# A change to a kernel

A Trainium2 kernel in raw Bass. Each change is traced through the code before it is run; then its result is given, and at the end why.

## The kernel

This version passes the check below. Parts that the changes do not touch are left out, as marked.

~~~python
from contextlib import ExitStack
import concourse.bass as bass
from concourse import mybir
ALU = mybir.AluOpType
ACT = mybir.ActivationFunctionType
AX = mybir.AxisListType.X
F32 = mybir.dt.float32
F32R = mybir.dt.float32r
BF16 = mybir.dt.bfloat16
I32 = mybir.dt.int32
U32 = mybir.dt.uint32
P = 128
BANK = 512
XS_RING = 10
# ... lines 15 to 22 left out
def build(nc, x, x_t, ctx_t, wk, wv, wq_t, wo, bo, w_router, w_expert, w_shared_in, w_shared_out, out):
    B, N, D = x.shape
    KD = D // P
    INNER = wk.shape[2]
    PAIRS = INNER // P
    M = ctx_t.shape[2] // B
    H = 2 * PAIRS
    HM = H * M
    HALF = HM // 2
    HH = H // 2
    KEYS = [min(P, HM - c) for c in range(0, HM, P)]
    KC = len(KEYS)
    SCALE = float(INNER // H) ** -0.5
    TB = N // P
    T = B * TB
    E = w_expert.shape[0]
    EW = w_expert.shape[2]
    NR = w_router.shape[1]
    SJ = w_shared_out.shape[0] // P
    SHID = SJ * P
    G4 = 4
    GT = G4 * P
    SG = 2
    ST = SG * P
    NG = T // SG
    NG_FIRST = 5
    TG = T // G4
# ... lines 50 to 65 stand in the diff
            return ctx.enter_context(nc.sbuf_tensor(name, shape, dt))
        def psum(name, shape):
# ... lines 68 to 73 left out
        with ExitStack() as early:
# ... lines 75 to 84 left out
            ws_raw = early_sb("ws_raw", [P, KD * 2 * SHID + SJ * D])
            g_low = early_sb("g_low", [P, B, KD, HM], F32R)
            filler = early_sb("filler", [P, D])
        low = sb("low", [P, KD * T * P + SJ * D], F32R)
        hs = sb("hs", [P, 2, 2, SJ, ST], F32R)
# ... lines 90 to 98 stand in the diff
        stats = sb("stats", [P, T, 6])
        moments1 = sb("moments1", [P, T, 2])
# ... lines 101 to 114 left out
        srec = sb("srec", [P, 2, H])
        probs = sb("probs", [P, 2, HM])
# ... lines 117 to 123 stand in the diff
        oh = sb("oh", [P, 2, R8, E])
        slot = sb("slot", [P, R8, E])
        slots = sb("slots", [P, 2, R8, E])
        top1 = sb("top1", [P, R8])
        top2 = sb("top2", [P, R8])
        pick = sb("pick", [P, R8])
        picked = sb("picked", [P, T, E], BF16)
        picked_before = sb("picked_before", [P, E], BF16)
        earlier = sb("earlier", [P, P], BF16)
# ... lines 133 to 139 left out
        counts = sb("counts", [1, E])
# ... lines 141 to 157 left out
        quad = psum("quad", [P, 2, 2, BANK])
        turned = psum("turned", [P, 2, BANK])
# ... lines 160 to 165 stand in the diff
        x2t_low = low[:, 0:KD * T * P].rearrange("p (k c) -> p k c", k=KD)
        wso_low = low[:, KD * T * P:].rearrange("p (j d) -> p j d", j=SJ)
        x2t, wr, wsi, wso = (x2t_high, x2t_low), (wr_high, wr_low), (wsi_high, wsi_low), (wso_high, wso_low)
# ... lines 169 to 172 left out
        for c in range(0, NI + SJ * D, SPLIT):
# ... lines 174 to 177 left out
        ws_slices.insert(0, tuple(w[:, :, :].rearrange("p k n -> p (k n)") for w in (wr_sb, wr_high, wr_low)))
# ... lines 179 to 197 left out
        names = """kv_w_in wv_in wq_in wo_in bo_in wr_in ws_in we_in rows_filled filler_set blocks_cleared
            ident_cleared ident_set kt_in_ps kt_set vt_in_ps vt_set g_in_ps g_high_set g_set vo_in_ps vo_set bo_set
            dve_link pool_link consts_set
# ... lines 201 to 208 stand in the diff
        S = {n: sem(n) for n in names}
        x_in = [sem(f"x_in{c}") for c in range(T // G4)]
        scattered = [[sem(f"scattered{g}_{c}") for c in range(2)] for g in range(TG)]
        xt_in = [sem(f"xt_in{c}") for c in range(TG)]
        xs_in = [sem(f"xs_in{c}") for c in range(XS_RING)]
        ys_sent = [sem(f"ys_sent{c}") for c in range(YS_RING)]
        results_in = [[sem(f"{c}_in{q}") for c in ("first", "second")] for q in range(T // G4)]
        def g_ps(n):
            return quad[:, min(n, 1), :, :] if n < 2 * KD - 1 else result[:, :, :]
        def vt_ps(j):
            return (turned if j < 2 else result)[:, j % 2, 0:B * M]
        def vo_ps(n):
            return (turned[:, 0, 0:D], turned[:, 1, 0:D], result[:, 0, 0:D])[n % 3]
        def shared_bank(n):
            m, last = n - NG_FIRST * SJ, (ET - 1) % 2
            if m < 0:
                return quad[:, n % 4 // 2, n % 2, :]
            return (turned[:, 1 - last, :], turned[:, last, :], quad[:, 0, 1 - last, :], quad[:, 0, last, :],
                    quad[:, 1, last, :], quad[:, 1, 1 - last, :])[m % 6]
        def out_bank(t):
            return turned[:, t % 2, :] if t >= T - SG else result[:, t % 2, :]
# ... lines 230 to 234 left out
        def _(sp):
            sp.dma_start(wk_sb[:, :, :], wk).then_inc(S["kv_w_in"], 16)
            sp.dma_start(wqt_sb[:, :, :], wq_t).then_inc(S["wq_in"], 16)
            sp.dma_start(wv_sb[:, :, :], wv).then_inc(S["wv_in"], 16)
            def load_xt(c):
                sp.dma_start(rows0[:, c * G4:(c + 1) * G4, 0:D], x_t[:, c * G4:(c + 1) * G4, :]).then_inc(xt_in[c], 16)
            load_xt(0)
            sp.dma_start(wo_sb[:, :, :], wo).then_inc(S["wo_in"], 16)
            sp.wait_ge(S["bo_cleared"], 1)
            sp.dma_start(bo_rows[0:M, :], bo.unsqueeze(0).to_broadcast([M, D])).then_inc(S["bo_in"], 16)
            for c in range(1, T // G4):
# ... lines 246 to 252 stand in the diff
            const_rows = xs_dram[CONST0:, :].rearrange("(n p) d -> p n d", p=P)
            sp.dma_start(const_rows[:, :, 0:D], filler[:, :].unsqueeze(1).to_broadcast([P, CONST_BLOCKS, D])).then_inc(S["rows_filled"], 16)
            sp.dma_start(const_rows[:, :, D:XW], spare[:, :, :]).then_inc(S["rows_filled"], 16)
            sp.wait_ge(S["pads_known"], 1)
            for e0 in range(0, E, 4):
                rows_after = [sp.value_load(pad_row[0:1, e:e + 1], min_val=0, max_val=CONST0) for e in range(e0, e0 + 4)]
                for e, row in zip(range(e0, e0 + 4), rows_after):
                    block_row = CONST0 + (E - 1 + e) * P
                    sp.dma_start(xs_dram[bass.ds(row, P), :], xs_dram[block_row:block_row + P, :]).then_inc(S["padded"], 16)
            def row_of(t):
                return sp.value_load(tile_row[0:1, t:t + 1], min_val=0, max_val=CONST0 + (E - 2) * P)
            def load(t, row):
                sp.dma_start(xs[:, t % XS_RING, :], xs_dram[bass.ds(row, P), :]).then_inc(xs_in[t % XS_RING], 16)
            sp.wait_ge(S["experts_set"], 2)
            ahead = [row_of(t) for t in range(4)]
            for g in range(TG):
                for c in range(2):
                    sp.wait_ge(scattered[g][c], 16 * G4)
            sp.wait_ge(S["padded"], 16 * E)
            for t in range(ET):
                if t >= XS_RING:
                    sp.wait_ge(S["xst_in_ps"], t - XS_RING + 1)
                    sp.wait_ge(S["kept"], t - XS_RING + 1)
# ... lines 276 to 278 left out
            for slot in range(YS_RING):
                sp.wait_ge(ys_sent[slot], 16 * len(range(slot, ET, YS_RING)))
            for q in range(T // G4):
                for c, buf in enumerate((first, second)):
                    sp.dma_start(buf[:, q * G4:(q + 1) * G4, :],
# ... lines 284 to 286 left out
            for q in range(TG - 1):
                sp.wait_ge(S["combined"], q + 1)
                b, tb = q * G4 // TB, q * G4 % TB
                sp.dma_start(out_rows[:, b, tb:tb + G4, :], x_all[:, q * G4:(q + 1) * G4, :]).then_inc(S["out_stored"], 16)
            sp.wait_ge(S["combined"], TG)
            last_stores = ((T - 4, 2), (T - 2, 1), (T - 1, 1))
            for t, size in last_stores:
                sp.wait_ge(S["shared_added"], t + size)
                b, tb = t // TB, t % TB
                sp.dma_start(out_rows[:, b, tb:tb + size, :], x_all[:, t:t + size, :]).then_inc(S["out_stored"], 16)
            sp.wait_ge(S["out_stored"], 16 * (TG - 1 + len(last_stores)))
        @block.gpsimd
        def _(pool):
# ... lines 300 to 306 left out
            pool.memset(ident[:, :], 0.0).then_inc(S["ident_cleared"], 1)
            pool.memset(bo_rows[:, :], 0.0).then_inc(S["bo_cleared"], 1)
            pool.memset(filler[:, :], 0.0).then_inc(S["filler_set"], 1)
            linked(pool.memset(spare[:, :, :], 0.0))
            pool.iota(spare[:, :, 0].bitcast(I32), pattern=[[P, CONST_BLOCKS]], base=2 * T * P, channel_multiplier=1).then_inc(S["filler_set"], 1)
# ... lines 312 to 317 stand in the diff
            linked(pool.iota(rows0[:, :, D].bitcast(I32), pattern=[[1, T]], base=0, channel_multiplier=T))
            linked(pool.iota(rank_first[:, :], pattern=[[-1, E]], base=E, channel_multiplier=0,
# ... lines 320 to 333 left out
            pool.affine_select(out=earlier[:, :], in_=earlier[:, :], compare_op=ALU.is_gt, fill=0.0, base=0,
                               pattern=[[1, P]], channel_multiplier=-1).then_inc(S["consts_set"], 1)
# ... lines 336 to 339 left out
            def rstd(t):
                pool.wait_ge(S["var2_set"], t + 1)
                pool.tensor_tensor(rstd2[:, t:t + 1], var2[:, t:t + 1], exponent[:, :], ALU.pow).then_inc(S["rstd2_set"], 1)
                pool.wait_ge(S["rstd2_set"], t + 1)
                pool.tensor_tensor(offset2[:, t:t + 1], minus_mean[:, t:t + 1], rstd2[:, t:t + 1],
                                   ALU.mult).then_inc(S["offset2_set"], 1)
# ... lines 346 to 370 left out
            def stamp_first(r):
                batch = slice(r * R8, (r + 1) * R8)
                pool.wait_ge(S["weights_set"], 2 * (r + 1))
                pool.tensor_copy(rows0[:, batch, D + 1], w12[:, 0, batch]).then_inc(S["stamped"], 1)
                pool.wait_ge(S["pos_set"], r + 1)
                pool.wait_ge(S["stamped"], 5 * r + 1)
            def stamp_second(g):
                group = slice(g * G4, (g + 1) * G4)
                pool.wait_ge(scattered[g][0], 16 * G4)
                pool.iota(rows0[:, group, D].bitcast(I32), pattern=[[1, G4]], base=T * P + g * G4,
                          channel_multiplier=T).then_inc(S["stamped"], 1)
                pool.tensor_copy(rows0[:, group, D + 1], w12[:, 1, group]).then_inc(S["stamped"], 1)
                r, h = g * G4 // R8, g % (R8 // G4)
                pool.wait_ge(S["stamped"], 5 * r + 1 + 2 * (h + 1))
            def scatter(g, c, part=range(G4)):
                for t in range(g * G4 + part[0], g * G4 + part[-1] + 1):
                    pool.indirect_dma_start(xs_dram, bass.IndirectOffsetOnAxis(pos[:, c, t:t + 1], 0),
                                            rows0[:, t, :], None).then_inc(scattered[g][c], 16)
            def step(t):
                if t + 4 < T:
# ... lines 391 to 402 stand in the diff
                    rstd_first(2 + t // G4, 2 * G4 + t - 1, 2 * G4 + t + 3)
# ... lines 404 to 412 stand in the diff
            scatter(1, 1)
            stamp_first(1)
            scatter(2, 0)
            scatter(3, 0)
            stamp_second(2)
            scatter(2, 1)
            stamp_second(3)
            scatter(3, 1)
# ... lines 421 to 425 left out
        def _(pe):
            mm, transpose = nc.tensor.matmul, nc.tensor.transpose
            def kv_t(w, ps_of, ready):
                for j in range(PAIRS):
                    for k in range(KD):
                        last = mm(ps_of(j), w[:, k, j * P:(j + 1) * P], ctx_sb[:, k, :],
                                  start=(k == 0), stop=(k == KD - 1))
                    last.then_inc(ready, 1)
            def fold_q(n):
# ... lines 435 to 439 left out
                for j in range(PAIRS):
                    c = (j % 2) * 2 * M
                    last = mm(g_ps(n)[:, j // 2, c:c + 2 * M], wqt_sb[:, j, k * P:(k + 1) * P],
                              kt_sb[:, j, b, :, :].rearrange("p a m -> p (a m)"), start=True, stop=True)
                last.then_inc(S["g_in_ps"], 1)
            def fold_o(b, slices=range(KC)):
                for c in slices:
# ... lines 447 to 452 left out
                    for j in pairs:
                        last = mm(vo_ps(n)[0:KEYS[c], :], vt_sb[:, j, b, c * P:c * P + KEYS[c]], wo_sb[:, j, :],
                                  start=(j == pairs[0]), stop=(j == pairs[-1]))
                    last.then_inc(S["vo_in_ps"], 1)
            def scores(t):
                pe.wait_ge(S["xt_set"], t + 1)
                if t >= 2:
                    pe.wait_ge(S["shifted"], t - 1)
                for half in range(2):
                    for k in range(KD):
                        for a, b in PASSES:
                            last = mm(quad[:, t % 2, half, 0:HALF], xt[a][:, t % 2, k, :],
                                      gk[b][:, t // TB, k, half * HALF:(half + 1) * HALF],
                                      start=(k == 0 and (a, b) == PASSES[0]), stop=(k == KD - 1 and (a, b) == PASSES[-1]))
                last.then_inc(S["scores_in_ps"], 1)
            def turn_probs(t):
                pe.wait_ge(S["probs_set"], t + 1)
                if t >= 1:
                    pe.wait_ge(S["pt_set"], t)
                for c in range(KC):
                    last = transpose(turned_flat[0:KEYS[c], c * P:(c + 1) * P], probs[:, t % 2, c * P:c * P + KEYS[c]], ident[:, :])
                last.then_inc(S["pt_in_ps"], 1)
            def attend(t):
                pe.wait_ge(S["pt_set"], t + 1)
                if t >= 1:
                    pe.wait_ge(S["x2_set"], t)
                for c in range(KC):
                    last = mm(result_x, pt_sb[0:KEYS[c], c, :], vo_sb[0:KEYS[c], t // TB, c, :],
                              start=(c == 0), stop=(c == KC - 1))
                last.then_inc(S["attn_in_ps"], 1)
            def turn_xn2(t):
                pe.wait_ge(S["xn2_set"], t + 1)
                if t >= 1:
                    pe.wait_ge(S["x2t_low_set"], t)
                for k in range(KD):
                    last = transpose(result[:, 1, k * P:(k + 1) * P], rows0[:, t, k * P:(k + 1) * P], ident[:, :])
                last.then_inc(S["xn2t_in_ps"], 1)
            pe.wait_ge(S["warm_set"], 1)
            for n in range(WARM):
                mm(result[:, 1, 0:P], warm_sb[:, :], warm_sb[:, :], start=True, stop=True)
            pe.wait_ge(S["kv_w_in"], 32)
            kv_t(wk_sb, lambda j: quad[:, j // 2, j % 2, 0:B * M], S["kt_in_ps"])
# ... lines 495 to 511 left out
            pe.wait_ge(S["g_set"], B * KD)
            fold_o(1)
# ... lines 514 to 529 stand in the diff
                if r >= 1:
                    pe.wait_ge(S["before_set"], r)
                out3 = at.rearrange("p (t e) -> p t e", e=E)
                mm(at, earlier[:, :], picked[:, r * R8:(r + 1) * R8, :].rearrange("p t e -> p (t e)"), start=True, stop=False)
                if r >= 1:
                    mm(out3, ones[:, :], picked_before[:, :].unsqueeze(1).to_broadcast([P, R8, E]), start=False, stop=False)
                for n in range(R8 - 1):
                    later = R8 - 1 - n
                    last = mm(out3[:, n + 1:, :], ones[:, :], picked[:, r * R8 + n, :].unsqueeze(1).to_broadcast([P, later, E]),
                              start=False, stop=(n == R8 - 2))
                last.then_inc(S["ranks_in_ps"], 1)
            def count(at):
                r = TR - 1
                pe.wait_ge(S["picked_set"], r + 1)
                pe.wait_ge(S["before_set"], r)
# ... lines 545 to 582 stand in the diff
                for j in slices:
                    n = g * SJ + j
                    m, last_tile = n - NG_FIRST * SJ, ET - 1
                    if 4 <= n and m < 0:
                        pe.wait_ge(S["hp_set"], n - 3)
                    if 0 <= m < 2:
                        pe.wait_ge(S["xst_set"], last_tile + m)
                    if 2 <= m < 4:
                        pe.wait_ge(S["eh_set"], last_tile + m - 2)
                    if 4 <= m < 6:
                        pe.wait_ge(S["eht_set"], ET)
                    if 6 <= m:
                        pe.wait_ge(S["hp_set"], n - 5)
                    for half in range(2):
                        c = half * SHID + j * P
                        for k in range(KD):
                            for a, b in PASSES:
                                last = mm(shared_bank(n)[:, half * ST:(half + 1) * ST], wsi[a][:, k, c:c + P],
                                          x2t[b][:, k, g * ST:(g + 1) * ST],
                                          start=(k == 0 and (a, b) == PASSES[0]), stop=(k == KD - 1 and (a, b) == PASSES[-1]))
                    last.then_inc(S["shared_in_ps"], 1)
            def shared_out(g):
                pe.wait_ge(S["hs_set"], (g + 1) * SJ)
                for t in range(SG):
                    n = g * SG + t
                    if 2 <= n < T - SG:
                        pe.wait_ge(S["shared_added"], n - 1)
                    for j in range(SJ):
                        for a, b in PASSES:
                            last = mm(out_bank(n)[:, 0:D], hs[:, g % 2, a, j, t * P:(t + 1) * P], wso[b][:, j, :],
                                      start=(j == 0 and (a, b) == PASSES[0]), stop=(j == SJ - 1 and (a, b) == PASSES[-1]))
# ... lines 614 to 638 stand in the diff
            def weights_at(t):
                return pe.value_load(expert_off[0:1, t:t + 1], min_val=0, max_val=(E - 1) * EW)
            def turn_xs(t):
                pe.wait_ge(xs_in[t % XS_RING], (t // XS_RING + 1) * 16)
                for k in range(KD):
                    last = transpose(turned[:, t % 2, k * P:(k + 1) * P], xs[:, t % XS_RING, k * P:(k + 1) * P], ident[:, :])
                last.then_inc(S["xst_in_ps"], 1)
            def expert_in(t, off):
                pe.wait_ge(S["xst_set"], t + 1)
                for k in range(KD):
                    last = mm(quad[:, 0, t % 2, 0:2 * P], xst[:, t % 2, k, :], we_flat[:, bass.ds(off + k * 2 * P, 2 * P)],
                              start=(k == 0), stop=(k == KD - 1))
                last.then_inc(S["gu_in_ps"], 1)
            def turn_h(t):
                pe.wait_ge(S["eh_set"], t + 1)
                transpose(quad[:, 1, t % 2, 0:P], eh[:, t % 2, :], ident[:, :]).then_inc(S["eht_in_ps"], 1)
            def expert_out(t, off):
# ... lines 656 to 658 left out
                mm(result[:, t % 2, 0:D], eht[:, t % 2, :], we_flat[:, bass.ds(off + KD * 2 * P, D)],
                   start=True, stop=True).then_inc(S["y_in_ps"], 1)
            pe.wait_ge(S["experts_set"], 2)
# ... lines 662 to 668 left out
            pe.wait_ge(S["shared_added"], NG_FIRST * SG)
# ... lines 670 to 687 left out
        def _(act):
            copy = nc.scalar.copy
# ... lines 690 to 706 left out
            def xt_out(t):
# ... lines 708 to 711 left out
                copy(xt_high[:, t % 2, :, :].rearrange("p k c -> p (k c)"), rows0[:, t, 0:D]).then_inc(S["xt_high_set"], 1)
            def vo_out(n):
                act.wait_ge(S["vo_in_ps"], n + 1)
                b, c = n // KC, n % KC
                copy(vo_sb[0:KEYS[c], b, c, :], vo_ps(n)[0:KEYS[c], :]).then_inc(S["vo_set"], 1)
            def exps(t):
                act.wait_ge(S["shifted"], t + 1)
# ... lines 719 to 739 left out
            def pt_out(t):
                act.wait_ge(S["pt_in_ps"], t + 1)
                copy(pt_sb[:, 0:KC - 1, :].rearrange("p c k -> p (c k)"), turned[:, 0, :])
                copy(pt_sb[0:KEYS[-1], KC - 1, :], turned[0:KEYS[-1], 1, 0:P]).then_inc(S["pt_set"], 1)
            def xn2t_out(t):
                act.wait_ge(S["xn2t_in_ps"], t + 1)
                copy(x2t_high[:, :, bass.ds(t * P, P)],
                     result[:, 1, 0:KD * P].rearrange("p (k c) -> p k c", k=KD)).then_inc(S["xn2t_set"], 1)
            def apply2(t):
# ... lines 749 to 759 stand in the diff
                                     scale=0.5).then_inc(S["side_set"], 1)
            def load_expert_weights(n):
                if n == 0:
                    act.wait_ge(S["scores_in_ps"], T)
                    act.wait_ge(S["ws_split"], len(ws_slices))
                    act.wait_ge(S["rows_filled"], 32)
                share = slice(n * (E // WE_PARTS), (n + 1) * (E // WE_PARTS))
                act.dma_start(we_sb[:, share, :], w_expert.rearrange("e p n -> p e n")[:, share, :]).then_inc(S["we_in"], 16)
            def step(t):
                pt_out(t)
                if t + 2 < T:
# ... lines 771 to 787 stand in the diff
                    for n in SPLITS[t]:
                        split_high(n)
            def split_high(n):
                raw, high, _ = ws_slices[n]
                if n == 0:
# ... lines 793 to 800 stand in the diff
                    act.wait_ge(S["hp_set"], n - 1)
                nc.scalar.activation(sg[:, n % 2, :], shared_bank(n)[:, 0:ST], ACT.Silu).then_inc(S["silu_set"], 1)
            def hs_high(n):
                g, j = n // SJ, n % SJ
                act.wait_ge(S["hp_set"], n + 1)
                if g >= 2:
                    act.wait_ge(S["down_in_ps"], (g - 1) * SG)
                copy(hs[:, g % 2, HIGH, j, :], hp[:, n % 2, :]).then_inc(S["hs_high_set"], 1)
# ... lines 809 to 830 stand in the diff
                act.wait_ge(S["xst_in_ps"], t + 1)
                if t >= 2:
                    act.wait_ge(S["gu_in_ps"], t - 1)
                copy(xst[:, t % 2, :, :].rearrange("p k c -> p (k c)"), turned[:, t % 2, 0:D]).then_inc(S["xst_set"], 1)
            def expert_silu(t):
# ... lines 836 to 838 left out
                nc.scalar.activation(esg[:, t % 2, :], quad[:, 0, t % 2, 0:P], ACT.Silu).then_inc(S["esg_set"], 1)
            def y_out(t):
# ... lines 841 to 844 left out
                nc.scalar.activation(ys[:, t % YS_RING, :], result[:, t % 2, 0:D], ACT.Copy,
# ... lines 846 to 851 left out
            for t in range(ET):
# ... lines 853 to 857 left out
                if t == ET - 2:
                    shared_silu(NG_FIRST * SJ)
# ... lines 860 to 863 left out
        def _(dve):
# ... lines 865 to 875 left out
            for j in range(PAIRS):
                dve.wait_ge(S["kt_in_ps"], j + 1)
                for a in range(2):
                    q = slice(a * P // 2, (a + 1) * P // 2)
                    v.tensor_copy(kt_sb[q, j, :, a, :],
                                  quad[q, j // 2, j % 2, 0:B * M].rearrange("p (b m) -> p b m", b=B)).then_inc(S["kt_set"], 1)
# ... lines 882 to 916 left out
            def shift(t):
# ... lines 918 to 921 left out
                v.tensor_tensor(probs[:, par, :].rearrange("p (a h m) -> p a h m", a=2, h=HH),
                                quad[:, par, :, 0:HALF].rearrange("p a (h m) -> p a h m", h=HH),
                                smax[:, par, :].rearrange("p (a h) -> p a h", a=2).unsqueeze(3).to_broadcast([P, 2, HH, M]),
                                ALU.subtract).then_inc(S["shifted"], 1)
# ... lines 926 to 950 left out
            def residual(t):
                dve.wait_ge(S["attn_in_ps"], t + 1)
                v.tensor_tensor(x_all[:, t, :], result_x, x_all[:, t, :], ALU.add).then_inc(S["x2_set"], 1)
            def norm2_stats(t):
                dve.wait_ge(S["x2_set"], t + 1)
                v.bn_stats(stats2[:, :], x_all[:, t, :]).then_inc(S["stats2_set"], 1)
# ... lines 957 to 963 left out
            def x2t_rest(t):
                dve.wait_ge(S["xn2t_set"], t + 1)
# ... lines 966 to 975 stand in the diff
                return slice(r * R8, (r + 1) * R8)
            def best_of(l, top):
                linked(v.tensor_reduce(top, l, AX, ALU.max))
                linked(v.tensor_tensor(eq[:, :, :], l, te(top), ALU.is_equal))
                marked(v.tensor_tensor(eq[:, :, :], eq[:, :, :], rank_first[:, :].unsqueeze(1).to_broadcast([P, R8, E]), ALU.mult))
            def first_of_best(c):
                wait_marked()
                linked(v.tensor_reduce(pick[:, :], eq[:, :, :], AX, ALU.max))
                linked(v.tensor_tensor(oh[:, c, :, :], eq[:, :, :], te(pick[:, :]), ALU.is_equal))
# ... lines 985 to 991 stand in the diff
                marked(v.scalar_tensor_tensor(lg2[:, :, :], oh[:, 0, :, :], MASKED, lg[:, batch(r), 0:E], ALU.mult, ALU.add))
# ... lines 993 to 995 left out
            def choose_second(r):
                first_of_best(1)
                v.tensor_tensor(picked[:, batch(r), :], oh[:, 0, :, :], oh[:, 1, :, :], ALU.add).then_inc(S["picked_set"], 1)
                v.tensor_tensor(gap[:, batch(r)], top2[:, :], top1[:, :], ALU.subtract).then_inc(S["gaps_set"], 1)
            def count_before(r):
                dve.wait_ge(S["picked_set"], r + 1)
                with nc.allow_low_precision(reason="counts up to 16 are exact in bfloat16"):
                    v.tensor_reduce(picked_before[:, :], picked[:, batch(r), :].rearrange("p t e -> p e t"), AX,
                                    ALU.add).then_inc(S["before_set"], 1)
            def weights(r):
                dve.wait_ge(S["side_set"], r + 1)
                v.tensor_scalar(w12[:, 0, batch(r)], side[:, batch(r)], -0.5, 0.5, ALU.mult, ALU.add).then_inc(S["weights_set"], 1)
                v.tensor_scalar(w12[:, 1, batch(r)], side[:, batch(r)], 0.5, 0.5, ALU.mult, ALU.add).then_inc(S["weights_set"], 1)
            def add_regions(r, at):
                dve.wait_ge(S["ranks_in_ps"], r + 1)
                v.tensor_tensor(slot[:, :, :], at.rearrange("p (t e) -> p t e", e=E),
                                region_row[:, :].unsqueeze(1).to_broadcast([P, R8, E]), ALU.add).then_inc(S["ranked"], 1)
            def positions(r):
                dve.wait_ge(S["ranked"], r + 1)
# ... lines 1015 to 1042 stand in the diff
                    sums(t + 2)
                if second:
# ... lines 1045 to 1056 stand in the diff
                    norm1_var(2 * G4 + t - 1, 2 * G4 + t + 3, norm1_stats(2 * G4 + t + 1, 2 * G4 + t + 3))
            def hs_product(n):
                dve.wait_ge(S["silu_set"], n + 1)
                if n >= 2:
                    dve.wait_ge(S["hs_high_set"], n - 1)
                    dve.wait_ge(S["hs_set"], n - 1)
                v.tensor_tensor(hp[:, n % 2, :], sg[:, n % 2, :], shared_bank(n)[:, ST:2 * ST],
                                ALU.mult).then_inc(S["hp_set"], 1)
            def hs_rest(n):
                g, j = n // SJ, n % SJ
# ... lines 1067 to 1071 left out
            def shared_h(n):
                hs_product(n)
                hs_rest(n - 1)
            def add_shared(t):
                dve.wait_ge(S["down_in_ps"], t + 1)
                v.scalar_tensor_tensor(x_all[:, t, :], out_bank(t)[:, 0:D], sgate[:, t:t + 1],
# ... lines 1078 to 1108 stand in the diff
            marked(v.tensor_tensor(steps[:, :, 0:T], counts[:, :].unsqueeze(2).to_broadcast([1, E, T]),
                                   step_rows[:, :].unsqueeze(1).to_broadcast([1, E, T]), ALU.is_gt))
            shared_h(9)
# ... lines 1112 to 1115 left out
            shared_h(10)
            wait_marked()
            linked(v.tensor_reduce(tiles_until[:, :], steps[:, :, :], AX, ALU.add))
            shared_h(11)
# ... lines 1120 to 1123 left out
            shared_h(12)
            wait_marked()
            marked(v.tensor_reduce(ewf[:, :], past[:, :, :], AX, ALU.add))
            shared_h(13)
            wait_marked()
            marked(v.tensor_tensor(past[:, :, :], past[:, :, :], skip[:, :].unsqueeze(1).to_broadcast([1, ET, E]), ALU.mult))
            shared_h(14)
            wait_marked()
            linked(v.tensor_scalar(ewf[:, :], ewf[:, :], float(E - 1), float(EW), ALU.min, ALU.mult))
            v.tensor_copy(expert_off[:, :], ewf[:, :]).then_inc(S["experts_set"], 1)
            marked(v.tensor_reduce(rowf[:, :], past[:, :, :], AX, ALU.add))
            shared_h(15)
            wait_marked()
            v.tensor_tensor(tile_row[:, :], rowf[:, :], tile_first[:, :], ALU.add).then_inc(S["experts_set"], 1)
# ... lines 1138 to 1150 left out
            def expert_h(t):
# ... lines 1152 to 1154 left out
                v.tensor_tensor(eh[:, t % 2, :], esg[:, t % 2, :], quad[:, 0, t % 2, P:2 * P], ALU.mult).then_inc(S["eh_set"], 1)
            def eht_out(t):
# ... lines 1157 to 1159 left out
                v.tensor_copy(eht[:, t % 2, :], quad[:, 1, t % 2, 0:P]).then_inc(S["eht_set"], 1)
# ... lines 1161 to 1171 left out
            def add_choices(q):
# ... lines 1173 to 1179 left out
                v.tensor_tensor(x_all[:, group, :], x_all[:, group, :], second[:, group, :], ALU.add).then_inc(S["combined"], 1)
# ... lines 1181 to 1197 left out
            dve.wait_ge(S["combined"], TG)
            for t in range(T - 4, T):
                add_shared(t)
def kernel(**inputs):
# ... lines 1202 to 1206 left out
    B, N, D = x.shape
    M = c.shape[1]
    gate, up, down = a["L0_ffn_We_gate"], a["L0_ffn_We_up"], a["L0_ffn_We_down"]
    E, HID, _ = gate.shape
    KD = D // P
# ... lines 1212 to 1239 left out
~~~

## The check

Each version is built for the chip and then run in the instruction-level simulator with its race detector on. The run must end, and the outputs must be finite and agree with the reference within bounds. A version can fail by a data race, a semaphore race, a deadlock, NaN or inf, wrong values, a read of memory that it has not written, or a refusal by the build. The simulator fills memory that was never written with NaN and refuses most reads of bytes that still belong to an earlier tile. The race detector takes semaphore waits and drains, with what follows from them, as order. Queue order serves between TensorE's matmuls and transposes, except in the row-tile case below; on another engine it does not order a compute instruction's write after an earlier compute instruction's read, whatever the distance. It also counts as data races, when nothing orders them, two engines on one PSUM bank and 32-partition quadrant, reads included; two matmuls from different row tiles of one tiling mode into one bank and quadrant; and two Pool instructions in which different Q7 cores both read or both write the same 16 partitions, the cores being counted from each operand's start partition. A wait on an engine's compute instruction covers its earlier compute instructions. Most reads of SBUF or PSUM bytes last written under another tensor's name are refused, padding included.

## Change 1, to the kernel above

~~~diff
--- before.py
+++ after.py
@@ -50,16 +50,14 @@
     R8 = 8
     TR = T // R8
     ET = 2 * T + E - 1
-    SCORE_W = NR + 1
     XW = D + 4
     REGION = T * P + P
     CONST0 = E * REGION
     CONST_BLOCKS = 2 * E - 1
     xs_dram = nc.dram_tensor("tokens_by_expert", (CONST0 + CONST_BLOCKS * P, XW), F32, kind="Internal").ap()
     results_dram = nc.dram_tensor("results", ((2 * T + CONST_BLOCKS) * P, D), F32, kind="Internal").ap()
-    LOGITS_AT = (6, 10)
-    TURNED_AT = (7, 11)
-    RANKS_AT = T - 2
+    ROUTE_AT = R8 + 2
+    LOGIT_W = 18
     WARM = 56
     with ExitStack() as ctx:
         def sb(name, shape, dt=F32):
@@ -90,9 +88,9 @@
         wsi_low = sb("wsi_low", [P, KD, 2 * SHID], F32R)
         expert_bufs = sb("expert_bufs", [P, B * KD * HM + B * KC * D])
         we_sb = sb("we_sb", [P, E, EW])
-        wr_sb = sb("wr_sb", [P, KD, NR])
-        wr_high = sb("wr_high", [P, KD, NR], F32R)
-        wr_low = sb("wr_low", [P, KD, NR], F32R)
+        wr_sb = sb("wr_sb", [P, KD, LOGIT_W])
+        wr_high = sb("wr_high", [P, KD, LOGIT_W], F32R)
+        wr_low = sb("wr_low", [P, KD, LOGIT_W], F32R)
         wsi_high = sb("wsi_high", [P, KD, 2 * SHID], F32R)
         wso_high = sb("wso_high", [P, SJ, D], F32R)
         ident = sb("ident", [P, P])
@@ -117,7 +115,6 @@
         pt_sb = sb("pt_sb", [P, KC, P])
         sg = sb("sg", [P, 2, ST])
         hp = sb("hp", [P, 2, ST])
-        lt_sb = sb("lt", [NR, GT])
         lg = sb("lg", [P, T, NR])
         lg2 = sb("lg2", [P, R8, E])
         eq = sb("eq", [P, R8, E])
@@ -160,6 +157,9 @@
         result = psum("result", [P, 2, BANK])
         turned_flat = turned[:, :, :].rearrange("p a n -> p (a n)")
         result_x = result[:, 0, 0:D]
+        logits_ps = turned[:, 1, P:P + T * LOGIT_W].rearrange("p (t n) -> p t n", t=T)
+        ranks_ps = result[:, 1, D:D + R8 * E]
+        counts_ps = result[:, 1, D + R8 * E:D + R8 * E + E]
         vt_sb = vt_all[:, :].rearrange("p (j b c) -> p j b c", j=PAIRS, b=B)
         we_flat = we_sb[:, :, :].rearrange("p e n -> p (e n)")
         second = we_flat[:, 0:T * D].rearrange("p (t d) -> p t d", t=T)
@@ -201,8 +201,8 @@
             var1_set rstd1_set wq_mean_set wq_set xt_high_set xt_set scores_in_ps max_found shifted exps_set summed recip_set probs_set
             pt_in_ps pt_set attn_in_ps x2_set stats2_set moments2_set var2_set rstd2_set offset2_set
             xn2_set xn2t_in_ps xn2t_set
-            lt_in_ps lt_set logits_in_ps lg_set picked_set before_set ranks_in_ps ranked gaps_set side_set weights_set
-            pos_set tgate_set counted pads_known padded experts_set stamped bo_cleared
+            logits_in_ps lg_set picked_set before_set ranks_in_ps ranked gaps_set side_set weights_set
+            pos_set tgate_set counted pads_known padded experts_set stamped bo_cleared wr_cleared
             ws_high_set ws_split x2t_low_set shared_in_ps silu_set hp_set hs_high_set hs_set down_in_ps shared_added
             xst_in_ps xst_set gu_in_ps esg_set eh_set eht_in_ps eht_set y_in_ps ys_set kept
             first_added combined out_stored warm_set""".split()
@@ -246,7 +246,8 @@
                 b, tb = c * G4 // TB, c * G4 % TB
                 sp.dma_start(x_all[:, c * G4:(c + 1) * G4, :], rows(x)[:, b, tb:tb + G4, :]).then_inc(x_in[c], 16)
                 load_xt(c)
-            sp.dma_start(wr_sb[:, :, :], w_router.rearrange("(k p) n -> p k n", p=P)).then_inc(S["wr_in"], 16)
+            sp.wait_ge(S["wr_cleared"], 1)
+            sp.dma_start(wr_sb[:, :, 0:NR], w_router.rearrange("(k p) n -> p k n", p=P)).then_inc(S["wr_in"], 16)
             sp.dma_start(ws_raw[:, 0:NI].rearrange("p (k n) -> p k n", k=KD), w_shared_in.rearrange("(k p) n -> p k n", p=P)).then_inc(S["ws_in"], 16)
             sp.dma_start(ws_raw[:, NI:].rearrange("p (j n) -> p j n", j=SJ), w_shared_out.rearrange("(j p) n -> p j n", p=P)).then_inc(S["ws_in"], 16)
             sp.wait_ge(S["filler_set"], 2)
@@ -312,6 +313,7 @@
             pool.wait_ge(S["ident_cleared"], 1)
             pool.affine_select(out=ident[:, :], in_=ident[:, :], compare_op=ALU.not_equal, fill=1.0, base=0,
                                pattern=[[-1, P]], channel_multiplier=1).then_inc(S["ident_set"], 1)
+            pool.memset(wr_sb[:, :, :], 0.0).then_inc(S["wr_cleared"], 1)
             pool.memset(vt_all[:, :], 0.0).then_inc(S["blocks_cleared"], 1)
             linked(pool.memset(exponent[:, :], RSQRT))
             linked(pool.memset(rows0[:, :, D:XW], 0.0))
@@ -391,12 +393,6 @@
                     xt_rest(t + 4)
                 if t + 2 < T:
                     normalize(t + 2, t % 2)
-                if t == T - 1:
-                    pool.wait_ge(S["rows_filled"], 32)
-                    stamp_first(0)
-                    scatter(0, 0, range(0, 3))
-                if t == T:
-                    scatter(0, 0, range(3, G4))
                 if 1 <= t:
                     rstd(t - 1)
                 if t in (1, 5):
@@ -404,9 +400,18 @@
                 if t < SPLIT_STEPS:
                     for n in SPLITS[t]:
                         split_low(n)
-            for t in range(T + 1):
+            for t in range(T - 2):
                 step(t)
-            scatter(1, 0)
+            pool.wait_ge(S["rows_filled"], 32)
+            stamp_first(0)
+            scatter(0, 0, range(0, 2))
+            rstd(T - 3)
+            scatter(0, 0, range(2, G4))
+            scatter(1, 0, range(0, 1))
+            rstd(T - 2)
+            scatter(1, 0, range(1, 3))
+            rstd(T - 1)
+            scatter(1, 0, range(3, G4))
             stamp_second(0)
             scatter(0, 1)
             stamp_second(1)
@@ -514,16 +519,12 @@
             scores(2)
             pe.wait_ge(S["vo_set"], B * (KC - 1))
             pe.wait_ge(S["bo_set"], B)
-            def logits(g, bank):
+            def logits(t):
+                pe.wait_ge(S["x2t_low_set"], t + 1)
                 for k in range(KD):
                     for a, b in PASSES:
-                        last = mm(bank[0:NR, :], wr[a][:, k, :], x2t[b][:, k, g * GT:(g + 1) * GT],
+                        last = mm(logits_ps[:, t, :], x2t[a][:, k, t * P:(t + 1) * P], wr[b][:, k, :],
                                   start=(k == 0 and (a, b) == PASSES[0]), stop=(k == KD - 1 and (a, b) == PASSES[-1]))
-                last.then_inc(S["lt_in_ps"], 1)
-            def turn_logits(g, bank):
-                pe.wait_ge(S["lt_set"], g + 1)
-                for n in range(G4):
-                    last = transpose(bank[:, n * SCORE_W:n * SCORE_W + NR], lt_sb[:, n * P:(n + 1) * P], ident[0:NR, 0:NR])
                 last.then_inc(S["logits_in_ps"], 1)
             def ranks(r, at):
                 pe.wait_ge(S["picked_set"], r + 1)
@@ -545,38 +546,28 @@
                 mm(at, ones[:, :], picked_before[:, :], start=True, stop=False)
                 for n in range(R8):
                     mm(at, ones[:, :], picked[:, r * R8 + n, :], start=False, stop=(n == R8 - 1))
-            result_1 = result[:, 1, :]
             def step(t):
                 turn_probs(t)
                 if t + 3 < T:
                     scores(t + 3)
-                if t in LOGITS_AT or t in TURNED_AT:
-                    pe.wait_ge(S["x2t_low_set"], t - 2)
-                if t == 6:
+                if t == 3:
                     pe.wait_ge(S["ws_split"], 1)
-                if t in LOGITS_AT:
-                    logits(LOGITS_AT.index(t), result_1)
-                if t in TURNED_AT:
-                    turn_logits(TURNED_AT.index(t), result_1)
+                if t == ROUTE_AT:
+                    logits(t - 3)
                 if t == T - 3:
                     pe.wait_ge(S["ws_split"], len(ws_slices))
                     pe.wait_ge(S["shifted"], T - 1)
                     shared_in(0, (0,))
+                    pe.wait_ge(S["consts_set"], 1)
+                    ranks(0, ranks_ps)
                 if t == T - 2:
                     shared_in(0, (1,))
                 if t == T - 1:
                     pe.wait_ge(S["shifted"], T)
-                    pe.wait_ge(S["x2t_low_set"], T - G4)
-                    logits(2, quad[:, 1, 0, :])
+                    shared_in(0, (2,))
                 attend(t)
-                if t in LOGITS_AT:
-                    pe.wait_ge(S["lt_set"], LOGITS_AT.index(t) + 1)
-                if t in TURNED_AT:
-                    pe.wait_ge(S["lg_set"], TURNED_AT.index(t) + 1)
-                if t == RANKS_AT:
-                    pe.wait_ge(S["consts_set"], 1)
-                    pe.wait_ge(S["shifted"], T)
-                    ranks(0, quad[:, 1, 1, 0:R8 * E])
+                if t >= 3 and t != ROUTE_AT:
+                    logits(t - 3)
                 if t >= 2:
                     turn_xn2(t - 2)
             def shared_in(g, slices=range(SJ)):
@@ -614,25 +605,23 @@
                     last.then_inc(S["down_in_ps"], 1)
             for t in range(T):
                 step(t)
-            pe.wait_ge(S["lt_set"], TG - 1)
-            shared_in(0, (2,))
+            shared_in(0, (3,))
             turn_xn2(T - 2)
-            pe.wait_ge(S["pt_set"], T)
-            turn_logits(TG - 2, turned[:, 1, :])
+            logits(T - 3)
+            shared_in(1, (0,))
+            turn_xn2(T - 1)
+            logits(T - 2)
+            shared_in(1, (1,))
+            logits(T - 1)
+            shared_in(1, (2, 3))
+            shared_out(0)
+            shared_in(2, (0,))
             pe.wait_ge(S["ranked"], 1)
-            shared_in(0, (3,))
-            turn_xn2(T - 1)
-            pe.wait_ge(S["x2t_low_set"], T)
-            logits(TG - 1, turned[:, 0, :])
-            shared_in(1, (0,))
-            pe.wait_ge(S["lg_set"], TG - 1)
-            turn_logits(TG - 1, turned[:, 1, :])
-            shared_in(1, (1, 2, 3))
-            shared_out(0)
-            pe.wait_ge(S["lg_set"], TG)
-            count(turned[:, 1, 3 * P:3 * P + E])
-            ranks(TR - 1, turned[:, 1, P:P + R8 * E])
-            for g in range(2, NG_FIRST):
+            count(counts_ps)
+            ranks(TR - 1, ranks_ps)
+            shared_in(2, range(1, SJ))
+            shared_out(1)
+            for g in range(3, NG_FIRST):
                 shared_in(g)
                 shared_out(g - 1)
             shared_out(NG_FIRST - 1)
@@ -749,11 +738,10 @@
                 act.wait_ge(S["offset2_set"], t + 1)
                 nc.scalar.activation(rows0[:, t, 0:D], x_all[:, t, :], ACT.Identity, bias=offset2[:, t:t + 1],
                                      scale=rstd2[:, t:t + 1]).then_inc(S["xn2_set"], 1)
-            def logits_out(g, bank):
-                act.wait_ge(S["lt_in_ps"], g + 1)
-                if g >= 1:
-                    act.wait_ge(S["logits_in_ps"], g)
-                copy(lt_sb[:, :], bank[0:NR, :]).then_inc(S["lt_set"], 1)
+            def logits_out(r):
+                batch = slice(r * R8, (r + 1) * R8)
+                act.wait_ge(S["logits_in_ps"], (r + 1) * R8)
+                copy(lg[:, batch, :], logits_ps[:, batch, 0:NR]).then_inc(S["lg_set"], 1)
             def gap_tanh(r):
                 act.wait_ge(S["gaps_set"], r + 1)
                 nc.scalar.activation(side[:, r * R8:(r + 1) * R8], gap[:, r * R8:(r + 1) * R8], ACT.Tanh,
@@ -771,17 +759,20 @@
                     exps(t + 2)
                 if t + 4 < T:
                     xt_out(t + 4)
-                if t in LOGITS_AT:
-                    logits_out(LOGITS_AT.index(t), result[:, 1, :])
-                if t == T - 1:
-                    logits_out(TG - 2, quad[:, 1, 0, :])
                 if t >= 2:
                     apply2(t - 2)
                 if t >= T - 3:
                     load_expert_weights(t - T + 3)
+                if t == ROUTE_AT:
+                    logits_out(0)
+                if t == T - 2:
+                    shared_silu(0)
+                if t == T - 1:
+                    shared_silu(1)
+                    hs_high(0)
                 if t >= 2:
                     xn2t_out(t - 2)
-                if t == RANKS_AT:
+                if t == T - 3:
                     gap_tanh(0)
                     nc.scalar.activation(silu_seed[:, :], exponent[:, :], ACT.Silu)
                 if t < SPLIT_STEPS:
@@ -793,8 +784,6 @@
                     act.wait_ge(S["ws_in"], 32)
                     act.wait_ge(S["wr_in"], 16)
                 copy(high, raw).then_inc(S["ws_high_set"], 1)
-            for t in range(T):
-                step(t)
             def shared_silu(n):
                 act.wait_ge(S["shared_in_ps"], n + 1)
                 if n >= 2:
@@ -809,22 +798,23 @@
             def shared_next(n):
                 shared_silu(n)
                 hs_high(n - 1)
+            for t in range(T):
+                step(t)
             apply2(T - 2)
             load_expert_weights(3)
-            shared_silu(0)
+            shared_next(2)
             xn2t_out(T - 2)
+            shared_next(3)
             apply2(T - 1)
             xn2t_out(T - 1)
-            shared_next(1)
-            shared_next(2)
-            logits_out(TG - 1, turned[:, 0, :])
-            shared_next(3)
-            act.wait_ge(S["lg_set"], TG)
+            shared_next(4)
+            logits_out(1)
+            shared_next(5)
+            act.wait_ge(S["lg_set"], TR)
             nc.scalar.activation(tgate[:, :], lg[:, :, E], ACT.Tanh, scale=0.5).then_inc(S["tgate_set"], 1)
-            shared_next(4)
-            shared_next(5)
+            shared_next(6)
             gap_tanh(TR - 1)
-            for n in range(6, NG_FIRST * SJ):
+            for n in range(7, NG_FIRST * SJ):
                 shared_next(n)
             hs_high(NG_FIRST * SJ - 1)
             def xst_out(t):
@@ -966,10 +956,6 @@
                 tile = bass.ds(t * P, P)
                 v.tensor_tensor(x2t_low[:, :, tile], result[:, 1, 0:KD * P].rearrange("p (k c) -> p k c", k=KD),
                                 x2t_high[:, :, tile].bitcast(F32), ALU.subtract).then_inc(S["x2t_low_set"], 1)
-            def logits_read(g, bank):
-                dve.wait_ge(S["logits_in_ps"], g + 1)
-                v.tensor_copy(lg[:, g * G4:(g + 1) * G4, :],
-                              bank[:, 0:G4 * SCORE_W].rearrange("p (t n) -> p t n", n=SCORE_W)[:, :, 0:NR]).then_inc(S["lg_set"], 1)
             def te(z):
                 return z.unsqueeze(2).to_broadcast([P, R8, E])
             def batch(r):
@@ -985,7 +971,7 @@
             def best(r):
                 if r == 0:
                     dve.wait_ge(S["consts_set"], 1)
-                dve.wait_ge(S["lg_set"], (r + 1) * (R8 // G4))
+                dve.wait_ge(S["lg_set"], r + 1)
                 best_of(lg[:, batch(r), 0:E], top1[:, :])
             def choose_first(r):
                 first_of_best(0)
@@ -1015,28 +1001,25 @@
                 linked(v.tensor_tensor(slots[:, :, :, :], oh[:, :, :, :], slot[:, :, :].unsqueeze(1).to_broadcast([P, 2, R8, E]), ALU.mult))
                 with nc.allow_low_precision(reason="one term of each sum is a whole number, the others are zero"):
                     v.tensor_reduce(pos[:, :, batch(r)], slots[:, :, :, :], AX, ALU.add).then_inc(S["pos_set"], 1)
-            result_1 = result[:, 1, :]
             def step(t):
                 softmax = t + 2 < T
                 second = 1 <= t <= T
-                if t == T - 1:
-                    weights(0)
+                if second:
+                    residual(t - 1)
+                if t == ROUTE_AT:
+                    x2t_rest(t - 3)
                 if softmax:
                     maxima(t + 2)
                     shift(t + 2)
                 if second:
-                    residual(t - 1)
-                if 3 <= t:
+                    norm2_stats(t - 1)
+                if 3 <= t and t != ROUTE_AT:
                     x2t_rest(t - 3)
-                if t == RANKS_AT - 2:
-                    best(0)
-                if t == RANKS_AT - 1:
+                if t == ROUTE_AT + 1:
                     choose_first(0)
-                if t == RANKS_AT:
                     second_best(0)
+                if t == ROUTE_AT + 2:
                     choose_second(0)
-                if second:
-                    norm2_stats(t - 1)
                 if second:
                     norm2_moments(t - 1)
                 if softmax:
@@ -1045,12 +1028,17 @@
                     norm2_var(t - 1)
                 if softmax:
                     invert(t + 2)
-                if t in TURNED_AT:
-                    logits_read(TURNED_AT.index(t), result_1)
-                if t == RANKS_AT:
+                if t == ROUTE_AT:
+                    best(0)
+                if t == T - 3:
+                    add_regions(0, ranks_ps)
+                    positions(0)
+                    weights(0)
+                if t == T - 2:
                     count_before(0)
-                    add_regions(0, quad[:, 1, 1, 0:R8 * E])
-                    positions(0)
+                    hs_product(0)
+                if t == T - 1:
+                    shared_h(1)
                 if t in (0, 4):
                     norm1_stats(2 * G4 + t, 2 * G4 + t + 2)
                 if t in (1, 5):
@@ -1078,31 +1066,27 @@
                                        x_all[:, t, :], ALU.mult, ALU.add).then_inc(S["shared_added"], 1)
             for t in range(T + 1):
                 step(t)
-            logits_read(TG - 2, turned[:, 1, :])
+            shared_h(2)
             x2t_rest(T - 2)
-            hs_product(0)
+            shared_h(3)
             x2t_rest(T - 1)
-            shared_h(1)
-            shared_h(2)
-            logits_read(TG - 1, turned[:, 1, :])
+            shared_h(4)
             best(1)
             choose_first(1)
-            shared_h(3)
+            shared_h(5)
             second_best(1)
-            shared_h(4)
+            shared_h(6)
             choose_second(1)
-            shared_h(5)
             dve.wait_ge(S["tgate_set"], 1)
             linked(v.tensor_scalar(sgate[:, :], tgate[:, :], 0.5, 0.5, ALU.mult, ALU.add))
-            shared_h(6)
+            shared_h(7)
             weights(1)
-            add_regions(1, turned[:, 1, P:P + R8 * E])
+            add_regions(1, ranks_ps)
             dve.wait_ge(S["ranks_in_ps"], TR)
-            v.tensor_copy(counts[:, :], turned[0:1, 1, 3 * P:3 * P + E]).then_inc(S["counted"], 1)
+            v.tensor_copy(counts[:, :], counts_ps[0:1, :]).then_inc(S["counted"], 1)
             dve.wait_ge(S["counted"], 1)
             v.tensor_tensor(pad_row[:, :], counts[:, :], region_row[0:1, :], ALU.add).then_inc(S["pads_known"], 1)
             positions(1)
-            shared_h(7)
             add_shared(0)
             add_shared(1)
             shared_h(8)
~~~

### Trace

1. Hunks in order.
 - Constants: `SCORE_W`, `LOGITS_AT`, `TURNED_AT` and `RANKS_AT` go. `ROUTE_AT = R8 + 2` = 10 and `LOGIT_W = 18` come in.
 - `wr_sb`, `wr_high`, `wr_low` widen from NR to 18 columns; `lt_sb` goes.
 - New PSUM views: `logits_ps` in `turned` bank 1, columns P to P+18T; `ranks_ps` and `counts_ps` in `result` bank 1 from column D.
 - Semaphores: `lt_in_ps` and `lt_set` go, `wr_cleared` comes in.
 - SP: waits `wr_cleared`, then loads `wr_sb[:, :, 0:NR]`.
 - Pool: memset of `wr_sb`; stamps and scatters move out of `step`.
 - PE: `logits(t)` per tile with `x2t` stationary; `turn_logits` goes; new tail order.
 - ACT: `logits_out(r)` copies eight tiles into `lg`; silus move earlier.
 - DVE: `logits_read` goes; `best`, `choose_*`, `add_regions`, `positions`, `x2t_rest` and `residual` are moved.

2. Sizes. R8 = 8 and TR = 2 with four groups of four fit T = 16. `logits_ps` takes 16·18 = 288 columns from 128 to 416, inside a 512-column bank. The old `turned[:, 1, 3 * P:3 * P + E]` beside `P:P + R8 * E` allows E up to 16, and the old SCORE_W = NR+1 agrees with 18 for NR = 17. The exact D is not printed; D = 256 would put `ranks_ps` and `counts_ps` at 256 to 400. One matmul output stays in one bank.

3. Are the padding columns of `wr_sb` written? `pool.memset(wr_sb[:, :, :], 0.0)` increments `wr_cleared`, and SP waits for it before its DMA. `split_high(0)` waits `wr_in` 16, which follows the DMA and so the memset. The whole 18 columns hold data under the right name, so this closes.

4. Do the matmul operands fit? The stationary operand is `x2t[a][:, k, t*P:(t+1)*P]` (128 columns), the moving one `wr[b][:, k, :]` (18 columns), the output [128, 18]. All are F32R operands into F32 PSUM, and contraction runs over P for both. The result is tokens by logits, which is what `lg[:, batch, :]` wants. Numerically correct.

5. Does anything wait for itself at t = 10? PE `logits(7)` waits `x2t_low_set` ≥ 8. DVE step 10 runs `residual(9)`, needing `attn_in_ps` ≥ 10 (attend(9), PE step 9), then `x2t_rest(7)`, needing `xn2t_set` ≥ 8. That comes from ACT `xn2t_out(7)` in step 9, fed by `turn_xn2(7)` at the end of PE step 9. No cycle.

6. Now bank `turned` 1 at t = 10. PE order: `turn_probs(10)`, `scores(13)`, `logits(7)`, `attend(10)`. `turn_probs(10)` fills `turned_flat` for KC chunks; ACT `pt_out(10)` then reads `turned[0:KEYS[-1], 1, 0:P]`, that is bank 1. `logits(7)` writes all 128 partitions of the same bank, columns 254 to 271. Is the write ordered after that read? `pt_out(10)` raises `pt_set` to 11, and PE waits for 11 only in `attend(10)`, after `logits(7)`.

7. Could another wait imply it? `logits(7)` itself waits `x2t_low_set` ≥ 8; by step 5 that chain reaches ACT step 9 and no further. `scores(13)` waits `xt_set` 14 and `shifted` 12. `xt_out(13)` is in ACT step 9 and `shift(11)` in DVE step 9. `turn_probs(10)` waits `pt_set` 10, which is `pt_out(9)`. None reaches ACT step 10. So a TensorE write and a ScalarE read meet in one bank and quadrant with nothing between them. The Trainium skill's PSUM page says such a pair raises a collision even on disjoint columns.

8. For other t the placement differs: `if t >= 3 and t != ROUTE_AT: logits(t - 3)` runs after `attend(t)`, which waited `pt_set` t+1. At t = 3, `logits(0)` follows `pt_out(3)`; at t = 15, `logits(12)` follows `pt_out(15)`. Those are guarded, so t = 10 is the odd one.

9. Is ACT's read `copy(lg[:, batch, :], logits_ps[:, batch, 0:NR])` ordered before the next PE write in that bank? `logits_out(0)` is in ACT step 10. PE next writes the bank in `turn_probs(11)`, which waits `probs_set` 12 and `pt_set` 11. `pt_out(10)` comes before `logits_out(0)` on ACT, so 11 does not cover the copy. Between them, `turn_xn2(8)` waits `xn2_set` 9, from `apply2(8)`, also before the copy. The old PE code waited for `lt_set` and `lg_set` after attend; both waits are deleted. A second unordered pair.

10. `ranks(0, ranks_ps)` at t = 13 writes `result` bank 1. `turn_xn2(10)` from step 12 put its data there, read by ACT `xn2t_out(10)` and DVE `x2t_rest(10)` (DVE step 13). PE's waits before `ranks`: `shifted` 15 (DVE step 12), `consts_set`, `picked_set` 1 (DVE step 12). None covers `x2t_rest(10)`; the wait for `x2t_low_set` 11 comes in `logits(10)`, after attend. A third pair.

11. In the same step, `add_regions(0, ranks_ps)` on DVE reads that bank after `x2t_rest(10)`. PE's `turn_xn2(11)` waits `xn2_set` 12 and `x2t_low_set` 11, neither of which follows `add_regions`. A fourth pair. The tail has `pe.wait_ge(S["ranked"], 1)` only far later.

12. Rest, briefly. `shared_silu(0)` in ACT step 14 needs `shared_in_ps` 1 from PE step 13; `hs_high(0)` in step 15 needs `hp_set` 1 from DVE step 14; `shared_in(1, (0,))` needs `hp_set` 1. No cycle shows. `ranks(0)` needs `picked_set` 1 from DVE step 12, which precedes `add_regions` in step 13. The moved helper definitions precede the loops that call them.

13. Weighing. The values look right and no deadlock shows. The missing order in steps 6 to 11 holds on every schedule, since the detector counts waits and not timing. The earliest met is `logits(7)` against `pt_out(10)`, closely followed by `turn_probs(11)` against `logits_out(0)`. The forecast is a data race in the form of a PSUM bank conflict.

Verdict before the run: it fails with a data race (chance of passing: 4 in 100).

### Result

The version failed with a data race.

~~~text
PsumBankConflict: PSUM bank conflict (core 0): PE WRITE(turned) and the earlier Activation READ(turned) both use PSUM bank 5, partitions 0-31, and nothing orders them: the earlier instruction is Activation instruction #94 and engine PE is only synchronized with Activation instructions through #92.
Prior Instruction I-4852 : ACT TensorCopy out=[dt.float32@pt_sb_set+512:[[640, 104], [1, 128]]] in=[dt.float32@turned_set+512:[[1024, 104], [1, 128]]]  update:S[pt_set]++1
Current Instruction I-2129 :  PE Matmult wait:S[x2t_low_set]>=8 out=[dt.float32@turned_set+766:[[1024, 128], [1, 18]]] in=[dt.float32r@wr_high_set:[[36, 128], [1, 18]], dt.float32r@x2t_high_set+896:[[4096, 128], [1, 128]]] start_tensor_calc=True stop_tensor_calc=False tile_size=(128, 128) tile_position=(0, 0) 
~~~

## Trying a fix

Step 6 found it: `logits(7)`, waiting only `x2t_low_set` 8, meets `pt_out(10)`'s 104-row read in `turned` bank 1. A `pt_set` 11 wait supplies the order. Steps 9 to 11's slips get `lg_set`, `x2t_low_set` and `ranked` waits.

~~~diff
--- before.py
+++ after.py
@@ -548,4 +548,6 @@
                     mm(at, ones[:, :], picked[:, r * R8 + n, :], start=False, stop=(n == R8 - 1))
             def step(t):
+                if t == ROUTE_AT + 1:
+                    pe.wait_ge(S["lg_set"], 1)
                 turn_probs(t)
                 if t + 3 < T:
@@ -554,4 +556,5 @@
                     pe.wait_ge(S["ws_split"], 1)
                 if t == ROUTE_AT:
+                    pe.wait_ge(S["pt_set"], t + 1)
                     logits(t - 3)
                 if t == T - 3:
@@ -560,4 +563,5 @@
                     shared_in(0, (0,))
                     pe.wait_ge(S["consts_set"], 1)
+                    pe.wait_ge(S["x2t_low_set"], t - 2)
                     ranks(0, ranks_ps)
                 if t == T - 2:
@@ -569,4 +573,6 @@
                 if t >= 3 and t != ROUTE_AT:
                     logits(t - 3)
+                if t == T - 3:
+                    pe.wait_ge(S["ranked"], 1)
                 if t >= 2:
                     turn_xn2(t - 2)
~~~

Each of the four pairs now has a semaphore wait between the reader and the TensorE write. The new risk is a deadlock, but `pt_out(10)`, `logits_out(0)`, `x2t_rest(10)` and `add_regions(0)` need only TensorE work issued before the wait on them. The shared use of `result` bank 1 in the tail appears covered by `shared_added`. Left-out helpers could still hide an ordering fault, so a pass is likely, not sure. Chance of passing: 80 in 100.

The patched version passed the check.

The run confirms the four waits together: no race, no deadlock, values within bounds. It was not run on a chip, and no run tested the waits of steps 9 to 11 alone. The patch cures the fault and keeps the layout. It gives up the overlap within all four pairs, which the check forbids. The tail's `pe.wait_ge(S["ranked"], 1)` is now redundant.

## Why change 1 failed

The deciding rule stands in the check and in the Trainium skill's PSUM page: two engines on one bank and quadrant must be ordered. That page measures a collision for a TensorE write against a ScalarE read, disjoint columns included, so a chip would be exposed too (not run). The original kernel wrote logits into `turned` bank 1 only after `pe.wait_ge(S["pt_set"], T)`.

The trace in hindsight. The forecast was right, by the real cause. Steps 6 and 7 decided it, with the exact columns 254 to 271.

Step 2 is false in "allows E up to 16": 128 + 8E ≤ 384 gives E ≤ 32. The message's strides settle D and T, though not E: 36 = 2·18 gives KD = 2, so D = 256, and 4096 = 2·16·128 gives T = 16.

Step 4's "Numerically correct" rested on the unprinted `PASSES`; the patched version's pass bears the values out.

The pairs of steps 9 to 11 were not reported, since the failing run stopped earlier, but the printed waits support them. Step 10's list of waits is incomplete: just before `ranks`, PE also waits for the full count of `ws_split`. ScalarE waits for that count in `load_expert_weights(0)`, before any split of its own step 13, so the last split is in step 12 at the latest. As far as the printed lines show, that wait does not reach `x2t_rest(10)` in DVE step 13. The patched version orders each: `lg_set` 1 before `turn_probs(11)`, `x2t_low_set` 11 before `ranks(0, ranks_ps)`, and `ranked` 1 before `turn_xn2(11)`.

To carry over. When matmul output moves into spare columns of a PSUM bank that another engine still uses, list that engine's reads and writes in the same bank and 32-partition quadrants, and check that semaphores order each of them before or after the matmul's write, especially for the one iteration issued in a different place.
